# A change to a kernel

A Trainium2 kernel in raw Bass. Each change is traced through the code before it is run; then its result is given, and at the end why.

## The inputs

From the reference program:

~~~python
kernel_name = 'mk_conv_seq_d4_conv_nchw512_r2_d4b286'
~~~

The reference program's inputs, by name, type and shape:

~~~text
x: float32 [1, 256, 32, 32]
L0_conv_w_qkv: float32 [384, 256]
L0_conv_w_proj: float32 [256, 128]
L0_conv_b_proj: float32 [256]
L0_conv_pos_bias: float32 [1, 8, 16, 16]
L0_conv_gamma: float32 [256]
L0_conv_beta: float32 [256]
L1_conv_gn_gamma: float32 [256]
L1_conv_gn_beta: float32 [256]
L1_conv_wq: float32 [256, 256]
L1_conv_bq: float32 [256]
L1_conv_wk: float32 [256, 256]
L1_conv_bk: float32 [256]
L1_conv_wv: float32 [256, 256]
L1_conv_bv: float32 [256]
L1_conv_wo: float32 [256, 256]
L1_conv_bo: float32 [256]
L2_conv_gamma: float32 [256]
L2_conv_beta: float32 [256]
L2_conv_w_qkv: float32 [768, 256]
L2_conv_b_qkv: float32 [768]
L2_conv_w_proj: float32 [256, 256]
L2_conv_b_proj: float32 [256]
L3_conv_Wq: float32 [128, 256]
L3_conv_bq: float32 [128]
L3_conv_Wk: float32 [128, 256]
L3_conv_bk: float32 [128]
L3_conv_Wv: float32 [256, 256]
L3_conv_bv: float32 [256]
L3_conv_Ws: float32 [32, 256]
L3_conv_bs: float32 [32]
L3_conv_We: float32 [32, 256]
L3_conv_be: float32 [32]
~~~

## The kernel

This version passes the check below. Parts that the changes do not touch are left out, as marked.

~~~python
from contextlib import ExitStack
import concourse.bass as bass
from concourse import mybir
F32 = mybir.dt.float32
F32R = mybir.dt.float32r
ALU = mybir.AluOpType
ACT = mybir.ActivationFunctionType
AX = mybir.AxisListType
P = 128
C = 256
KC = C // P
N = 1024
HALF = 512
NH = 8
TILES = N // P
DP = 32
LEAD = (16, 12, 12)
LAG = 2
STEPS = NH * TILES
E_BUFS = 4
LAYERS = 3
HEAD_DIM = (16, 32, 32)
POS_ROWS = 4
SPLIT_ROWS = tuple(3 * d + (POS_ROWS if d == 16 else 0) for d in HEAD_DIM)
SHIFT_ROW = P - 2
RING = 3
REC_PARTS = 8
NORM_GROUP = 8
EPS_LN = 1e-5
EPS_GN = (None, 1e5, 1e-5)
L3_COLS = 128 + 128 + 256 + 32
L3_DIM = 32
RES = 16
W_COLS = (3 * 128 + C, 4 * C, 4 * C)
def attention_chain(nc, x, w0, w1, w2, w3, pos_bias, cols, row3, out):
    ctx = ExitStack()
    with ctx:
        def sb(name, shape, dt=F32):
            return ctx.enter_context(nc.sbuf_tensor(name, shape, dt))
        def sem(name):
            return ctx.enter_context(nc.semaphore(name))
        X = sb("X", [P, KC, N])
        XN = sb("XN", [P, KC, N])
# ... lines 44 to 48 left out
        q_stack = sb("q_stack", [P, NH, N], F32R)
        k_stack = sb("k_stack", [P, NH, N], F32R)
        V = sb("V", [P, TILES, NH * DP])
        E = sb("E", [P, E_BUFS, N])
        ones = sb("ones", [P, P])
        att = sb("att", [P, KC, N])
        pv_sb = sb("pv_sb", [P, 2, HALF])
        den_sb = sb("den_sb", [P, 2, HALF])
        rec_sb = sb("rec_sb", [P, HALF])
        W = [sb(f"W{l}", [P, KC, W_COLS[l]]) for l in range(LAYERS)]
        W3 = sb("W3", [P, KC, L3_COLS + L3_DIM])
        col = sb("col", [P, 40])
        max16 = sb("max16", [P, 2, 2 * TILES])
        negmax = sb("negmax", [P, 2, TILES])
        mH = sb("mH", [TILES, 2, P], F32R)
        mL = sb("mL", [TILES, 2, P], F32R)
        ident = sb("ident", [P, P])
# ... lines 66 to 75 left out
        obias = sb("obias", [P, KC])
        eps = sb("eps", [P, 3])
        posH = sb("posH", [NH, N], F32R)
        posL = sb("posL", [NH, N], F32R)
        bias3 = sb("bias3", [P, L3_COLS])
        gate = sb("gate", [P, 4, TILES])
        energy = sb("energy", [P, 3, KC, L3_DIM])
        esum = sb("esum", [P, 3, KC])
        pos_v = E[0:NH, 1, 0:HALF].rearrange("p (y x) -> p y x", x=RES)
        pos_t = E[0:NH, 1, HALF:N].rearrange("p (y x) -> p y x", x=RES)
        pos_in = E[0:NH, 3, 0:RES * RES].rearrange("p (y x) -> p y x", x=RES)
        Ke = att[0:L3_DIM, 0, :]
        attT = att[0:L3_DIM, 1, 0:C]
        pos = att[0:NH, 0, :]
        QKV3 = E[:, :, :].rearrange("p a (b n) -> p (a b) n", n=HALF)
        QS3 = V[:, :, 0:L3_DIM]
        QK3 = V[:, :, P:2 * P]
        S = ctx.enter_context(nc.psum_tensor("S", [P, 2 * RING, HALF], F32))
        B = S[:, 0:RING, :]
        A = S[:, RING:2 * RING, :]
        PV = ctx.enter_context(nc.psum_tensor("PV", [P, HALF], F32))
        M = ctx.enter_context(nc.psum_tensor("M", [P, HALF], F32))
        B_PROJ, GAM, BET = [(0, 1), (12, 13), (24, 25)], [(2, 3), (14, 15), (26, 27)], [(4, 5), (16, 17), (28, 29)]
        BQ, BK, BV = [None, (6, 7), (18, 19)], [None, (8, 9), (20, 21)], [None, (10, 11), (22, 23)]
        BE = 30
        x_in, cols_in, w_in, w_v, pos_dma, row_in, out_dma = ([sem(f"x_in{i}") for i in range(2)], sem("cols_in"),
                                                         [sem(f"w_in{l}") for l in range(4)], sem("w_v"),
                                                         sem("pos_dma"), sem("row_in"), sem("out_dma"))
        const_set, ones_set, v_ones = sem("const_set"), sem("ones_set"), sem("v_ones")
        pool_chain, dve_chain, act_chain = sem("pool_chain"), sem("dve_chain"), sem("act_chain")
# ... lines 106 to 118 left out
        out_done, x_ready = sem("out_done"), sem("x_ready")
        stats_in, stat_ready, stat_done = sem("stats_in"), sem("stat_ready"), sem("stat_done")
        sd_ready = sem("sd_ready")
        vb_done = sem("vb_done")
        ln_in, ln_done, sq_ready = sem("ln_in"), sem("ln_done"), sem("sq_ready")
        rstd_ready, ln_scaled, ln_out, eps_read = sem("rstd_ready"), sem("ln_scaled"), sem("ln_out"), sem("eps_read")
        t_done, t_used, qs_ready, en_done, gate_sums, max_ready = sem("t_done"), sem("t_used"), sem("qs_ready"), sem("en_done"), sem("gate_sums"), sem("max_ready")
        attn3, at_done, at_used, ke_done, ke_used, vo_done, fin_ready = (sem("attn3"), sem("at_done"), sem("at_used"),
            sem("ke_done"), sem("ke_used"), sem("vo_done"), sem("fin_ready"))
        UNITS = [[("q", 0, 0), ("q", 0, 1), ("k", 0, 0), ("k", 0, 1), ("v", 0, 4), ("v", 4, 4)]]
        for _ in range(2):
            UNITS.append([("q", 0, 0), ("q", 0, 1), ("k", 0, 0), ("k", 0, 1)] + [("v", t, 2) for t in (0, 2, 4, 6)]
                         + [("q", 1, 0), ("q", 1, 1), ("k", 1, 0), ("k", 1, 1)])
        UNIT0 = [sum(len(u) for u in UNITS[:l]) for l in range(LAYERS)]
        QK0 = [sum(sum(x[0] != "v" for x in u) for u in UNITS[:l]) for l in range(LAYERS)]
        def qk_index(l, n):
            return QK0[l] + sum(x[0] != "v" for x in UNITS[l][:n])
        LATE = [{}, {8: 8, 9: 9, 10: 10, 11: 11}, {8: 8, 9: 9, 10: 10, 11: 11}]
        STACK_DMAS = 6
        def stack_count(l):
            return 16 * STACK_DMAS * (l + 1)
        REC_LAYER = 3 * REC_PARTS + 3
        def rec_count(l, h):
            return l * REC_LAYER + (REC_PARTS * (h // 2 + 1) if h < 6 else 3 * REC_PARTS + (1 if h == 6 else 3))
        def score_unit(i):
            return i // (2 * TILES), i // 2 % TILES, i % 2
        ROWS_STEP = (2, 4, 4)
        p0 = SPLIT_ROWS[0] - POS_ROWS
        UNIT_ORDER = (0, 2, 1, 3)
        QUARTER = HALF // 2
        block = ctx.enter_context(nc.Block())
        def head_source(l, h):
            return (0, 16 * h) if l == 0 else (h // 4, DP * (h % 4))
        def load_stack(eng, l, h, operands="qk"):
            c, p = head_source(l, h)
            rows = HEAD_DIM[l]
            for name in operands:
                stack, parts = (q_stack, (qH, qH, qL)) if name == "q" else (k_stack, (kH, kL, kH))
                for blk, src in enumerate(parts):
                    eng.dma_start(stack[rows * blk:rows * (blk + 1), h, :].bitcast(F32),
                                  src[p:p + rows, c, :].bitcast(F32)).then_inc(stack_dma[h], 16)
        @block.sync
        def _(sp):
            sp.dma_start(W[0][:, :, 0:2 * P], w0[:, :, 0:2 * P]).then_inc(w_in[0], 16)
            for half in range(2):
                sp.dma_start(X[:, :, HALF * half:HALF * (half + 1)],
                             x[:, :, HALF * half:HALF * (half + 1)].rearrange("c p n -> p c n")).then_inc(x_in[half], 16)
            sp.dma_start(W[0][:, :, 2 * P:], w0[:, :, 2 * P:]).then_inc(w_v, 16)
            sp.dma_start(W[1][:, :, :], w1).then_inc(w_in[1], 16)
            sp.dma_start(W[2][:, :, :], w2).then_inc(w_in[2], 16)
            sp.dma_start(W3[:, :, :], w3).then_inc(w_in[3], 16)
            sp.dma_start(bias3[:, :], row3.to_broadcast([P, L3_COLS])).then_inc(row_in, 16)
            for part, src in enumerate((posH, posL)):
                sp.wait_ge(pos_ready, part + 1)
                if part == 0:
                    sp.wait_ge(stacks_clear, 3)
                for dst, r in ((q_stack, p0 + 2 + part), (k_stack, p0 + part)):
                    sp.dma_start(dst[r:r + 1, :, :].bitcast(F32), src[:, :].bitcast(F32)).then_inc(pos_rows, 16)
            def shift_rows(l, h):
                n = l * NH + h
                sp.wait_ge(rows_used, 2 * (n + 1))
                for r, src in ((0, mH), (1, mL)):
                    row = SHIFT_ROW + r
                    sp.dma_start(q_stack[row:row + 1, h, :].bitcast(F32)
                                 .rearrange("o (t c) -> o t c", t=TILES),
                                 src[:, n % 2, :].bitcast(F32)).then_inc(shift_dma[n % 2], 16)
            for l in range(LAYERS):
                if l:
                    sp.wait_ge(b_done, 2 * STEPS * l)
                for part, name in enumerate("qk"):
                    sp.wait_ge(split_ready, QK0[l] + 2 * (part + 1))
                    load_stack(sp, l, 0, name)
                load_stack(sp, l, 1)
                for h in range(NH):
                    if h + 2 == 4 and l:
                        sp.wait_ge(split_ready, QK0[l] + 8)
                    if h + 2 < NH:
                        load_stack(sp, l, h + 2)
                    shift_rows(l, h)
            for n in range(4):
                sp.wait_ge(fin_ready, n + 1)
                sp.dma_start(out[n // 2, :, HALF * (n % 2):HALF * (n % 2 + 1)],
                             XN[:, n // 2, HALF * (n % 2):HALF * (n % 2 + 1)]).then_inc(out_dma, 16)
            sp.wait_ge(out_dma, 64)
        @block.gpsimd
        def _(pool):
            pool.dma_start(pos_in[:, :, :], pos_bias[0]).then_inc(pos_dma, 16)
            pool.memset(ones[:, :], 1.0).then_inc(ones_set, 1)
            pool.memset(k_stack[:, :, :].bitcast(F32), 0.0).then_inc(stacks_clear, 1)
            pool.memset(ident[:, :], 0.0).then_inc(pool_chain, 1)
            pool.memset(group_avg[:, :], 1.0 / NORM_GROUP).then_inc(pool_chain, 1)
            pool.memset(chan_avg[:, :], 1.0 / C).then_inc(const_set, 1)
            pool.memset(gather[:, :], 0.0).then_inc(pool_chain, 1)
            pool.memset(eps[:, 0:1], EPS_LN).then_inc(const_set, 1)
            pool.memset(eps[:, 1:2], EPS_GN[1]).then_inc(const_set, 1)
            pool.memset(eps[:, 2:3], EPS_GN[2]).then_inc(const_set, 1)
            pool.wait_ge(pool_chain, 3)
            pool.affine_select(out=ident[:, :], in_=ident[:, :], compare_op=ALU.not_equal, fill=1.0, base=0,
                               pattern=[[-1, P]], channel_multiplier=1).then_inc(const_set, 1)
            for par in range(2):
                for part in range(2):
                    out_cols = gather[:, 64 * part:64 * (part + 1)].rearrange("p (g j) -> p g j", j=DP)
                    pool.affine_select(out=out_cols, in_=out_cols, compare_op=ALU.not_equal, fill=1.0,
                                       base=-64 * par - DP // 2 * part, pattern=[[-DP, 2], [part - 1, DP]],
                                       channel_multiplier=1).then_inc(pool_chain, 1)
                if par == 0:
                    pool.wait_ge(pool_chain, 5)
            pool.memset(spare[:, 0:1], 0.0).then_inc(const_set, 1)
            ga = group_avg[:, :].rearrange("p (g j) -> p g j", j=NORM_GROUP)
            pool.affine_select(out=ga, in_=ga, compare_op=ALU.is_ge, fill=0.0, base=0,
                               pattern=[[-NORM_GROUP, P // NORM_GROUP], [0, NORM_GROUP]],
                               channel_multiplier=1).then_inc(pool_chain, 1)
            pool.wait_ge(pool_chain, 8)
            pool.affine_select(out=ga, in_=ga, compare_op=ALU.is_ge, fill=0.0, base=NORM_GROUP - 1,
                               pattern=[[NORM_GROUP, P // NORM_GROUP], [0, NORM_GROUP]],
                               channel_multiplier=-1).then_inc(const_set, 1)
            pool.memset(V[:, :, :], 1.0).then_inc(v_ones, 1)
            pool.wait_ge(stacks_clear, 3)
            for dst, r in ((q_stack, p0), (k_stack, p0 + 2), (k_stack, SHIFT_ROW)):
                pool.dma_start(dst[r:r + 2, :, :].bitcast(F32), ones[:, :]).then_inc(one_rows_in, 16)
            for l in range(LAYERS):
                for unit in LATE[l].values():
                    kind, c, half = UNITS[l][unit]
                    i, cols_ = qk_index(l, unit), slice(HALF * half, HALF * (half + 1))
                    pool.wait_ge(proj_used, UNIT0[l] + unit + 1)
                    pool.wait_ge(split_ready, i)
                    pool.tensor_tensor((qL if kind == "q" else kL)[:, c, cols_], q_full[:, i % 4, :],
                                       (qH if kind == "q" else kH)[:, c, cols_].bitcast(F32),
                                       ALU.subtract).then_inc(split_ready, 1)
                for h in range(NH):
                    n = l * NH + h
                    r = 64 * (h % 2)
                    last = h == NH - 1
                    if last:
                        pool.wait_ge(rec_ready, rec_count(l, h) - 1)
                    else:
                        pool.wait_ge(rec_ready, rec_count(l, h))
                    if h == 0 and l:
                        pool.wait_ge(out_done, 4 * l)
                    wide = QUARTER if last else HALF
                    for half in range(2):
                        src = slice(r + DP * half, r + DP * half + DP)
                        pool.tensor_tensor(att[DP * (h % 4):DP * (h % 4) + DP, h // 4, HALF * half:HALF * half + wide],
                                           pv_sb[src, h // 2 % 2, 0:wide], rec_sb[src, 0:wide], ALU.mult).then_inc(att_ready, 1)
        @block.scalar
        def _(act):
# ... lines 265 to 269 left out
            def link(ins):
                chain[0] += 1
                ins.then_inc(act_chain, 1)
                act.wait_ge(act_chain, chain[0])
# ... lines 274 to 302 left out
            def probabilities(l, i):
                h, t, half = score_unit(i)
                g, v = l * STEPS + i // 2, 2 * l * STEPS + i
                if g >= E_BUFS and half == 0:
                    act.wait_ge(pv_done, g + 1 - E_BUFS)
                act.wait_ge(b_done, v + 1)
                act.activation(E[:, g % E_BUFS, HALF * half:HALF * (half + 1)], B[:, v % RING, :],
                               ACT.Exp).then_inc(e_ready, 1)
            def sums_out(h):
                act.wait_ge(pv_done, TILES * (h + 1))
                if h:
                    act.wait_ge(gathered, h)
                act.activation(sums_sb[:, :], PV[:, :], ACT.Copy).then_inc(sums_ready, 1)
            def pv_out(l, h):
                n = l * NH + h
# ... lines 318 to 329 left out
                slot = h // 2 % 2
                act.activation(den_sb[r:r + 64, slot, :], bank[64:128, :], ACT.Copy).then_inc(pv_used, 1)
                act.activation(pv_sb[r:r + 64, slot, :], bank[0:64, :], ACT.Copy).then_inc(pv_used, 1)
            for l in range(LAYERS):
                if l == 1:
                    for i, u in enumerate(UNIT_ORDER):
                        cs = slice(HALF * (u % 2), HALF * (u % 2 + 1))
                        act.wait_ge(ln_in, i + 1)
                        act.activation(XN[:, u // 2, cs], att[:, u // 2, cs], ACT.Square).then_inc(sq_ready, 1)
                    act.wait_ge(ln_done, 3)
                    act.activation(rstd8[:, 0, :], M[:, 8:8 + TILES], ACT.Sqrt, bias=eps[:, 0:1]).then_inc(sd_ready, 1)
                    for i, u in enumerate(UNIT_ORDER):
                        c, cs = u // 2, slice(HALF * (u % 2), HALF * (u % 2 + 1))
                        act.wait_ge(ln_scaled, i + 1)
                        act.activation(X[:, c, cs], X[:, c, cs], ACT.Identity, scale=col[:, GAM[0][c]:GAM[0][c] + 1],
                                       bias=col[:, BET[0][c]:BET[0][c] + 1]).then_inc(ln_out, 1)
                if l:
                    act.wait_ge(stat_done, 2 * l)
                    act.activation(gsmall[:, 4, :], M[:, 4:6], ACT.Sqrt,
                                   bias=eps[:, l:l + 1]).then_inc(sd_ready, 1)
                    act.activation(spare[:, 1:2], eps[:, 0:1], ACT.Exp).then_inc(eps_read, 1)
                    act.wait_ge(qbias_set, l)
                for n in range(len(UNITS[l])):
# ... lines 353 to 368 left out
                if l < 2:
                    if l == 0:
                        act.wait_ge(const_set, 7)
                    else:
                        act.wait_ge(eps_read, 2)
                    act.activation(spare[:, 0:1], eps[:, 0:1], ACT.Sqrt).then_inc(eps_read, 1)
            act.wait_ge(row_in, 16)
            for c in range(2):
                act.wait_ge(ke_done, c + 1)
                act.activation(Ke[:, HALF * c:HALF * (c + 1)], S[0:L3_DIM, 2 + 3 * c, :], ACT.Identity,
                               bias=col[0:L3_DIM, BE:BE + 1]).then_inc(ke_used, 1)
            act.wait_ge(gate_sums, TILES)
            act.activation(gate[:, 1, :], gate[:, 0, :], ACT.Exp, scale=-1.0 / 128).then_inc(sd_ready, 1)
            act.wait_ge(max_ready, 1)
            for c in range(KC):
                act.activation(energy[:, 0, c, :], M[:, L3_DIM * c:L3_DIM * (c + 1)], ACT.Exp,
                               bias=esum[:, 0, c:c + 1], accum_out=esum[:, 1, c:c + 1]).then_inc(sd_ready, 1)
        @block.vector
        def _(dve):
            chain = [0]
            def link(ins):
                chain[0] += 1
                ins.then_inc(dve_chain, 1)
                dve.wait_ge(dve_chain, chain[0])
            dve.memset(q_stack[:, 0:NH // 2, :].bitcast(F32), 0.0).then_inc(stacks_clear, 1)
            dve.wait_ge(pos_dma, 16)
            pv_rows = pos_v[:, :, :].rearrange("p (y two) x -> p y two x", two=2)
# ... lines 396 to 412 left out
            dve.wait_ge(pos_ready, 1)
            dve.tensor_tensor(posL[:, :], pos, posH[:, :].bitcast(F32), ALU.subtract).then_inc(pos_ready, 1)
            dve.wait_ge(cols_in, 16)
            def split(l, n):
                kind, c, half = UNITS[l][n]
                i = qk_index(l, n)
                cols_ = slice(HALF * half, HALF * (half + 1))
                dve.wait_ge(proj_used, UNIT0[l] + n + 1)
                if n not in LATE[l].values():
                    dve.tensor_copy((qH if kind == "q" else kH)[:, c, cols_], q_full[:, i % 4, :]).then_inc(high_ready, 1)
                    dve.wait_ge(high_ready, 4 * l + n + 1)
                dve.tensor_tensor((qL if kind == "q" else kL)[:, c, cols_], q_full[:, i % 4, :],
                                  (qH if kind == "q" else kH)[:, c, cols_].bitcast(F32),
                                  ALU.subtract).then_inc(split_ready, 1)
            def maxima(l, i):
                h, t, half = score_unit(i)
# ... lines 429 to 432 left out
                dve.tensor_reduce(max16[:, n % 2, half * TILES + t:half * TILES + t + 1],
                                  A[:, u % RING, :], AX.X, ALU.max, negate=True).then_inc(a_used, 1)
                if t == TILES - 1 and half == 1:
                    dve.wait_ge(a_used, u + 1)
# ... lines 437 to 440 left out
            def max_rows(l, h):
                n = l * NH + h
                dve.wait_ge(rows_done, n + 1)
                if n >= 2:
                    dve.wait_ge(shift_dma[n % 2], 32 * (n // 2))
                dve.tensor_copy(mH[:, n % 2, :], M[0:TILES, 0:P]).then_inc(rows_used, 1)
                dve.wait_ge(rows_used, 2 * n + 1)
                dve.tensor_tensor(mL[:, n % 2, :], M[0:TILES, 0:P], mH[:, n % 2, :].bitcast(F32),
                                  ALU.subtract).then_inc(rows_used, 1)
            def reciprocals(l, pair, part):
                n = l * NH + 2 * pair
                if part == 0:
                    dve.wait_ge(pv_used, 2 * (n + 2))
                    dve.wait_ge(att_ready, 2 * n)
                    if l and pair == 0:
                        dve.wait_ge(att_tail, 2 * l)
                cs = slice(HALF // REC_PARTS * part, HALF // REC_PARTS * (part + 1))
                dve.reciprocal(rec_sb[:, cs], den_sb[:, pair % 2, cs]).then_inc(rec_ready, 1)
# ... lines 459 to 496 left out
            def unit_stats(u):
                dve.bn_stats(stats[:, u // 2, u % 2, :],
                             X[:, u // 2, HALF * (u % 2):HALF * (u % 2 + 1)]).then_inc(stats_in, 1)
            for l in range(LAYERS):
# ... lines 501 to 530 left out
                for i, u in enumerate(UNIT_ORDER):
# ... lines 532 to 534 left out
                    dve.scalar_tensor_tensor(out=X[:, c, cs], in0=S[:, u, :], scalar=obias[:, c:c + 1],
                                             in1=X[:, c, cs], op0=ALU.add, op1=ALU.add).then_inc(x_ready, 1)
                    if l == 1 and i:
                        dve.wait_ge(x_ready, 4 * l + i)
                        unit_stats(UNIT_ORDER[i - 1])
                dve.wait_ge(x_ready, 4 * (l + 1))
                if l == 1:
                    unit_stats(UNIT_ORDER[3])
                if l == 0:
                    for i, u in enumerate(UNIT_ORDER):
                        c, half = u // 2, u % 2
                        cs = slice(HALF * half, HALF * (half + 1))
                        dve.wait_ge(ln_done, half + 1)
                        dve.tensor_tensor(att[:, c, cs], X[:, c, cs], S[:, 4 + half, :], ALU.subtract).then_inc(ln_in, 1)
                    dve.wait_ge(sd_ready, 1)
                    dve.reciprocal(rstd8[:, 1, :], rstd8[:, 0, :]).then_inc(rstd_ready, 1)
                    dve.wait_ge(ln_in, 4)
                    for i, u in enumerate(UNIT_ORDER):
                        c, half = u // 2, u % 2
                        cs = slice(HALF * half, HALF * (half + 1))
                        dve.wait_ge(ln_done, 4 + half)
                        dve.tensor_tensor(X[:, c, cs], att[:, c, cs], B[:, half, :], ALU.mult).then_inc(ln_scaled, 1)
                        if i >= 2:
                            dve.wait_ge(ln_out, i - 1)
                            unit_stats(UNIT_ORDER[i - 2])
                    for i in (2, 3):
                        dve.wait_ge(ln_out, i + 1)
                        unit_stats(UNIT_ORDER[i])
            dve.wait_ge(row_in, 16)
            for t in range(TILES):
                b = t % 2
                dve.wait_ge(t_done, t + 1)
                dve.tensor_tensor(QKV3[:, t, :], B[:, b, :], bias3[:, 0:HALF], ALU.add).then_inc(dve_chain, 1)
                chain[0] += 1
                dve.tensor_tensor(QS3[:, t, :], A[:, b, 0:L3_DIM], bias3[:, HALF:L3_COLS],
                                  ALU.add).then_inc(t_used, 1)
                dve.wait_ge(dve_chain, chain[0])
                link(dve.tensor_tensor(QK3[:, t, :], QKV3[:, t, 0:P], QKV3[:, t, P:2 * P], ALU.mult))
                dve.tensor_reduce(gate[:, 0, t:t + 1], QK3[:, t, :], AX.X, ALU.add).then_inc(gate_sums, 1)
            dve.wait_ge(sd_ready, 4)
            link(dve.tensor_scalar(gate[:, 2, :], gate[:, 1, :], 1.0, None, ALU.add))
            link(dve.reciprocal(gate[:, 3, :], gate[:, 2, :]))
            for t in range(TILES):
                dve.tensor_scalar(QS3[:, t, :], QS3[:, t, :], gate[:, 3, t:t + 1], None,
                                  ALU.mult).then_inc(qs_ready, 1)
            dve.wait_ge(en_done, 1)
            dve.tensor_reduce(esum[:, 0, :], M[:, 0:KC * L3_DIM].rearrange("p (c d) -> p c d", c=KC), AX.X, ALU.max,
                              negate=True).then_inc(max_ready, 1)
            dve.wait_ge(sd_ready, 6)
            link(dve.reciprocal(esum[:, 2, :], esum[:, 1, :]))
            for c in range(KC):
                dve.tensor_scalar(energy[:, 1, c, :], energy[:, 0, c, :], esum[:, 2, c:c + 1], None,
                                  ALU.mult).then_inc(attn3, 1)
            dve.wait_ge(at_done, 1)
            dve.tensor_copy(attT[:, :], M[0:L3_DIM, 0:C]).then_inc(at_used, 1)
            for u in range(4):
                c, half = u // 2, u % 2
                cs = slice(HALF * half, HALF * (half + 1))
                dve.wait_ge(vo_done, u + 1)
                dve.tensor_tensor(XN[:, c, cs], S[:, u, :], X[:, c, cs], ALU.add).then_inc(fin_ready, 1)
        @block.tensor
        def _(pe):
            def keep_warm(n):
                for _ in range(n):
                    pe.matmul(PV[:, 0:P], ones[:, :], ones[:, :], start=True, stop=True)
            def projection(l, n, chunks=range(KC)):
                kind, c, half = UNITS[l][n]
                u = UNIT0[l] + n
# ... lines 603 to 620 left out
                if KC - 1 in chunks:
                    mm.then_inc(proj_done, 1)
            def scores_for_max(l, i):
                h, t, half = score_unit(i)
                u = 2 * l * STEPS + i
                if t == 0 and half == 0:
                    pe.wait_ge(stack_dma[h], stack_count(l))
                if u >= RING:
                    pe.wait_ge(a_used, u - RING + 1)
                pe.matmul(A[:, u % RING, :], q_stack[0:SHIFT_ROW, h, P * t:P * (t + 1)],
                          k_stack[0:SHIFT_ROW, h, HALF * half:HALF * (half + 1)],
                          start=True, stop=True).then_inc(a_done, 1)
            def transpose_max(l, h):
                n = l * NH + h
                pe.wait_ge(negmax_ready, n + 1)
                if n:
                    pe.wait_ge(rows_used, 2 * n)
                if l == 0 and h >= 3:
                    pe.wait_ge(pv_used, 2 * (h - 2))
                pe.transpose(M[0:TILES, 0:P], negmax[:, n % 2, :], ident[:, :]).then_inc(rows_done, 1)
            def scores(l, i):
                h, t, half = score_unit(i)
                v = 2 * l * STEPS + i
                if t == 0 and half == 0:
                    n = l * NH + h
                    pe.wait_ge(shift_dma[n % 2], 32 * (n // 2 + 1))
                if v >= RING:
                    pe.wait_ge(e_ready, v - RING + 1)
                pe.matmul(B[:, v % RING, :], k_stack[:, h, P * t:P * (t + 1)],
                          q_stack[:, h, HALF * half:HALF * (half + 1)],
                          start=True, stop=True).then_inc(b_done, 1)
            def values(l, s):
                g, h, t = l * STEPS + s, s // TILES, s % TILES
# ... lines 654 to 676 left out
            def gather_sums(h):
                pe.wait_ge(sums_ready, h + 1)
                pe.wait_ge(rows_used, 2 * min(h + 3, NH))
                if h:
                    pe.wait_ge(pv_used, 2 * h)
                pe.matmul(M[:, :], gather[:, :], sums_sb[:, :], start=True, stop=True).then_inc(gathered, 1)
            pe.wait_ge(ones_set, 1)
            keep_warm(18)
            for l in range(LAYERS):
# ... lines 686 to 741 left out
                if l:
                    for c in range(KC):
                        for kc in range(KC):
                            mm = pe.matmul(M[:, c:c + 1], W[l][:, kc, wo + P * c:wo + P * (c + 1)],
                                           col[:, BV[l][kc]:BV[l][kc] + 1], start=(kc == 0), stop=(kc == KC - 1))
                    mm.then_inc(vb_done, 1)
                pe.wait_ge(e_ready, 2 * STEPS * (l + 1))
                pe.wait_ge(a_used, 2 * STEPS * (l + 1))
                for kc in range(KC):
# ... lines 751 to 753 left out
                    for u in UNIT_ORDER:
# ... lines 755 to 757 left out
                        if kc == KC - 1:
                            mm.then_inc(out_done, 1)
                if l == 0:
                    for half in range(2):
                        pe.wait_ge(x_ready, 2 * (half + 1))
                        for kc in range(KC):
                            mm = pe.matmul(S[:, 4 + half, :], chan_avg[:, :], X[:, kc, HALF * half:HALF * (half + 1)],
                                           start=(kc == 0), stop=(kc == KC - 1))
                        mm.then_inc(ln_done, 1)
                    for t in range(TILES):
                        if t % 4 == 0:
                            pe.wait_ge(sq_ready, 2 + 2 * (t // 4))
                        for kc in range(KC):
                            mm = pe.matmul(M[:, 8 + t:9 + t], XN[:, kc, P * t:P * (t + 1)], chan_avg[:, 0:1],
                                           start=(kc == 0), stop=(kc == KC - 1))
                    mm.then_inc(ln_done, 1)
                    pe.wait_ge(rstd_ready, 1)
                    for t in range(TILES):
                        mm = pe.matmul(B[:, t // 4, P * (t % 4):P * (t % 4 + 1)],
                                       rstd8[:, 1, t:t + 1].to_broadcast([P, P]), ident[:, :], start=True, stop=True)
                        if t % 4 == 3:
                            mm.then_inc(ln_done, 1)
            pe.wait_ge(w_in[3], 16)
            pe.wait_ge(x_ready, 4 * LAYERS)
            for c in range(2):
                for kc in range(KC):
                    mm = pe.matmul(S[0:L3_DIM, 2 + 3 * c, :], W3[:, kc, L3_COLS:L3_COLS + L3_DIM],
                                   X[:, kc, HALF * c:HALF * (c + 1)], start=(kc == 0), stop=(kc == KC - 1))
                mm.then_inc(ke_done, 1)
            for t in range(TILES):
                b = t % 2
                if t >= 2:
                    pe.wait_ge(t_used, t - 1)
                for kc in range(KC):
                    pe.matmul(B[:, b, :], X[:, kc, P * t:P * (t + 1)], W3[:, kc, 0:HALF],
                              start=(kc == 0), stop=(kc == KC - 1))
                for kc in range(KC):
                    mm = pe.matmul(A[:, b, 0:L3_DIM], X[:, kc, P * t:P * (t + 1)], W3[:, kc, HALF:L3_COLS],
                                   start=(kc == 0), stop=(kc == KC - 1))
                mm.then_inc(t_done, 1)
            for c in range(KC):
                for t in range(TILES):
                    if c == 0:
                        pe.wait_ge(qs_ready, t + 1)
                    mm = pe.matmul(M[:, L3_DIM * c:L3_DIM * (c + 1)], QKV3[:, t, 256 + P * c:256 + P * (c + 1)],
                                   QS3[:, t, :], start=(t == 0), stop=(t == TILES - 1))
            mm.then_inc(en_done, 1)
            for c in range(KC):
                pe.wait_ge(attn3, c + 1)
                mm = pe.transpose(M[0:L3_DIM, P * c:P * (c + 1)], energy[:, 1, c, :], ident[:, :])
            mm.then_inc(at_done, 1)
            pe.wait_ge(at_used, 1)
            pe.wait_ge(ke_used, 2)
            for u in range(4):
                c, half = u // 2, u % 2
                pe.matmul(S[:, u, :], attT[:, P * c:P * (c + 1)], Ke[:, HALF * half:HALF * (half + 1)],
                          start=True, stop=True).then_inc(vo_done, 1)
def kernel(**inputs):
    import numpy as np
    from concourse import bacc
    from concourse.bass_utils import run_bass_kernel_spmd
    g = {k: np.ascontiguousarray(v) for k, v in inputs.items()}
    def chunks(w):
        return np.ascontiguousarray(w.reshape(KC, P, -1).transpose(1, 0, 2))
    wp0 = np.zeros((NH, DP, C), np.float32)
    wp0[:, 0:16] = g["L0_conv_w_proj"].T.reshape(NH, 16, C)
    w0 = chunks(np.concatenate([g["L0_conv_w_qkv"].T, wp0.reshape(NH * DP, C)], 1))
    w1 = chunks(np.concatenate([g[f"L1_conv_w{n}"].T for n in "qkvo"], 1))
    w2 = chunks(np.concatenate([g["L2_conv_w_qkv"].T, g["L2_conv_w_proj"].T], 1))
    w3 = chunks(np.concatenate([g[f"L3_conv_W{n}"].T for n in "qkvse"], 1))
    vectors = [g["L0_conv_b_proj"], g["L0_conv_gamma"], g["L0_conv_beta"],
               g["L1_conv_bq"], g["L1_conv_bk"], g["L1_conv_bv"],
               g["L1_conv_bo"], g["L1_conv_gn_gamma"], g["L1_conv_gn_beta"],
               g["L2_conv_b_qkv"][0:C], g["L2_conv_b_qkv"][C:2 * C], g["L2_conv_b_qkv"][2 * C:],
               g["L2_conv_b_proj"], g["L2_conv_gamma"], g["L2_conv_beta"]]
    cols = np.zeros((P, 40), np.float32)
    for i, v in enumerate(vectors):
        cols[:, 2 * i:2 * i + 2] = v.reshape(KC, P).T
    cols[0:L3_DIM, 30] = g["L3_conv_be"]
    row3 = np.concatenate([g[f"L3_conv_b{n}"] for n in "qkvs"])[None, :]
    arrays = {"x_in_dram": g["x"].reshape(KC, P, N), "w0_dram": w0, "w1_dram": w1, "w2_dram": w2, "w3_dram": w3,
              "pos_dram": g["L0_conv_pos_bias"], "cols_dram": cols, "row3_dram": row3}
    nc = bacc.Bacc("TRN2", target_bir_lowering=False, num_devices=1)
    args = [nc.dram_tensor(n, a.shape, mybir.dt.from_np(a.dtype), kind="ExternalInput").ap() for n, a in arrays.items()]
    out = nc.dram_tensor("out_dram", (KC, P, N), F32, kind="ExternalOutput").ap()
    attention_chain(nc, *args, out)
    r = run_bass_kernel_spmd(nc, [arrays], core_ids=[0])
    return r.results[0]["out_dram"].reshape(1, C, 32, 32)
~~~

## The check

Each version is built for the chip and then run in the instruction-level simulator with its race detector on. The run must end, and the outputs must be finite and agree with the reference within bounds. A version can fail by a data race, a semaphore race, a deadlock, NaN or inf, wrong values, a read of memory that it has not written, or a refusal by the build. The simulator fills memory that was never written with NaN and refuses most reads of bytes that still belong to an earlier tile.

## Change 1, to the kernel above

~~~diff
--- before.py
+++ after.py
@@ -28,8 +28,10 @@
 NORM_GROUP = 8
 EPS_LN = 1e-5
 EPS_GN = (None, 1e5, 1e-5)
-L3_COLS = 128 + 128 + 256 + 32
 L3_DIM = 32
+L3_QKS = 128 + 128 + L3_DIM
+L3_COLS = L3_QKS + C
+L3_STACK = 3 * L3_DIM
 RES = 16
 W_COLS = (3 * 128 + C, 4 * C, 4 * C)
 def attention_chain(nc, x, w0, w1, w2, w3, pos_bias, cols, row3, out):
@@ -56,7 +58,7 @@
         den_sb = sb("den_sb", [P, 2, HALF])
         rec_sb = sb("rec_sb", [P, HALF])
         W = [sb(f"W{l}", [P, KC, W_COLS[l]]) for l in range(LAYERS)]
-        W3 = sb("W3", [P, KC, L3_COLS + L3_DIM])
+        W3 = sb("W3", [P, KC, L3_COLS + L3_STACK])
         col = sb("col", [P, 40])
         max16 = sb("max16", [P, 2, 2 * TILES])
         negmax = sb("negmax", [P, 2, TILES])
@@ -79,17 +81,23 @@
         posL = sb("posL", [NH, N], F32R)
         bias3 = sb("bias3", [P, L3_COLS])
         gate = sb("gate", [P, 4, TILES])
-        energy = sb("energy", [P, 3, KC, L3_DIM])
+        energy = sb("energy", [P, KC, L3_DIM])
+        fold = sb("fold", [P, L3_DIM])
+        G_sb = sb("G_sb", [P, 3 * L3_DIM])
         esum = sb("esum", [P, 3, KC])
         pos_v = E[0:NH, 1, 0:HALF].rearrange("p (y x) -> p y x", x=RES)
         pos_t = E[0:NH, 1, HALF:N].rearrange("p (y x) -> p y x", x=RES)
         pos_in = E[0:NH, 3, 0:RES * RES].rearrange("p (y x) -> p y x", x=RES)
-        Ke = att[0:L3_DIM, 0, :]
-        attT = att[0:L3_DIM, 1, 0:C]
         pos = att[0:NH, 0, :]
-        QKV3 = E[:, :, :].rearrange("p a (b n) -> p (a b) n", n=HALF)
-        QS3 = V[:, :, 0:L3_DIM]
-        QK3 = V[:, :, P:2 * P]
+        XT = E[:, :, :].rearrange("p a n -> p (a n)")[:, 0:TILES * (C + 1)].rearrange("p (t c) -> p t c", t=TILES)
+        QK = V
+        QK_prod = pv_sb[:, :, :].rearrange("p a (t d) -> p (a t) d", d=P)
+        QS = att[:, 0, 0:TILES * L3_DIM].rearrange("p (t d) -> p t d", t=TILES)
+        Ke = att[L3_DIM:2 * L3_DIM, 1, :]
+        G_parts = den_sb[:, 0, 0:C + 1]
+        soft = rec_sb[:, 0:KC * L3_STACK].rearrange("p (c r d) -> p c r d", c=KC, r=3)
+        ke_stack = q_stack[0:L3_STACK, 0, :]
+        at_stack = q_stack[0:L3_STACK, 1, 0:C]
         S = ctx.enter_context(nc.psum_tensor("S", [P, 2 * RING, HALF], F32))
         B = S[:, 0:RING, :]
         A = S[:, RING:2 * RING, :]
@@ -122,9 +130,13 @@
         vb_done = sem("vb_done")
         ln_in, ln_done, sq_ready = sem("ln_in"), sem("ln_done"), sem("sq_ready")
         rstd_ready, ln_scaled, ln_out, eps_read = sem("rstd_ready"), sem("ln_scaled"), sem("ln_out"), sem("eps_read")
-        t_done, t_used, qs_ready, en_done, gate_sums, max_ready = sem("t_done"), sem("t_used"), sem("qs_ready"), sem("en_done"), sem("gate_sums"), sem("max_ready")
-        attn3, at_done, at_used, ke_done, ke_used, vo_done, fin_ready = (sem("attn3"), sem("at_done"), sem("at_used"),
-            sem("ke_done"), sem("ke_used"), sem("vo_done"), sem("fin_ready"))
+        t_done, t_used, xt_done, xt_used = sem("t_done"), sem("t_used"), sem("xt_done"), sem("xt_used")
+        gate_sums, gate_exp, qs_ready, fold_set = sem("gate_sums"), sem("gate_exp"), sem("qs_ready"), sem("fold_set")
+        parts_done, parts_used, G_done, G_used = sem("parts_done"), sem("parts_used"), sem("G_done"), sem("G_used")
+        en_done, max_ready, en_exp, soft_ready = sem("en_done"), sem("max_ready"), sem("en_exp"), sem("soft_ready")
+        at_done, at_ready, ke_done, ke_used, ke_ready = (sem("at_done"), sem("at_ready"), sem("ke_done"), sem("ke_used"),
+                                                         sem("ke_ready"))
+        vo_done, fin_dve, fin_act = sem("vo_done"), sem("fin_dve"), sem("fin_act")
         UNITS = [[("q", 0, 0), ("q", 0, 1), ("k", 0, 0), ("k", 0, 1), ("v", 0, 4), ("v", 4, 4)]]
         for _ in range(2):
             UNITS.append([("q", 0, 0), ("q", 0, 1), ("k", 0, 0), ("k", 0, 1)] + [("v", t, 2) for t in (0, 2, 4, 6)]
@@ -133,7 +145,7 @@
         QK0 = [sum(sum(x[0] != "v" for x in u) for u in UNITS[:l]) for l in range(LAYERS)]
         def qk_index(l, n):
             return QK0[l] + sum(x[0] != "v" for x in UNITS[l][:n])
-        LATE = [{}, {8: 8, 9: 9, 10: 10, 11: 11}, {8: 8, 9: 9, 10: 10, 11: 11}]
+        LATE = [{}, {2: 8, 5: 9, 8: 10, 10: 11}, {2: 8, 5: 9, 8: 10, 10: 11}]
         STACK_DMAS = 6
         def stack_count(l):
             return 16 * STACK_DMAS * (l + 1)
@@ -144,6 +156,7 @@
             return i // (2 * TILES), i // 2 % TILES, i % 2
         ROWS_STEP = (2, 4, 4)
         p0 = SPLIT_ROWS[0] - POS_ROWS
+        FINAL = (0, 1, 3, 4)
         UNIT_ORDER = (0, 2, 1, 3)
         QUARTER = HALF // 2
         block = ctx.enter_context(nc.Block())
@@ -196,7 +209,7 @@
                         load_stack(sp, l, h + 2)
                     shift_rows(l, h)
             for n in range(4):
-                sp.wait_ge(fin_ready, n + 1)
+                sp.wait_ge(fin_act if n % 2 else fin_dve, n // 2 + 1)
                 sp.dma_start(out[n // 2, :, HALF * (n % 2):HALF * (n % 2 + 1)],
                              XN[:, n // 2, HALF * (n % 2):HALF * (n % 2 + 1)]).then_inc(out_dma, 16)
             sp.wait_ge(out_dma, 64)
@@ -372,17 +385,28 @@
                     else:
                         act.wait_ge(eps_read, 2)
                     act.activation(spare[:, 0:1], eps[:, 0:1], ACT.Sqrt).then_inc(eps_read, 1)
-            act.wait_ge(row_in, 16)
-            for c in range(2):
-                act.wait_ge(ke_done, c + 1)
-                act.activation(Ke[:, HALF * c:HALF * (c + 1)], S[0:L3_DIM, 2 + 3 * c, :], ACT.Identity,
-                               bias=col[0:L3_DIM, BE:BE + 1]).then_inc(ke_used, 1)
+            act.activation(XT[:, :, C:C + 1], ones[:, 0:TILES].rearrange("p (t o) -> p t o", o=1), ACT.Copy).then_inc(xt_used, 1)
+            for t in range(TILES):
+                act.wait_ge(xt_done, t + 1)
+                act.activation(XT[:, t, 0:C], A[:, t % 2, 0:C], ACT.Copy).then_inc(xt_used, 1)
             act.wait_ge(gate_sums, TILES)
-            act.activation(gate[:, 1, :], gate[:, 0, :], ACT.Exp, scale=-1.0 / 128).then_inc(sd_ready, 1)
+            act.activation(gate[:, 1, :], gate[:, 0, :], ACT.Exp, scale=-1.0 / 128).then_inc(gate_exp, 1)
+            def key_out(half):
+                cs = slice(HALF * half, HALF * (half + 1))
+                act.wait_ge(ke_done, half + 1)
+                act.activation(Ke[:, cs], S[L3_DIM:2 * L3_DIM, 2 + 3 * half, :], ACT.Identity,
+                               bias=col[L3_DIM:2 * L3_DIM, BE:BE + 1]).then_inc(ke_used, 1)
+                act.activation(ke_stack[:, cs], S[0:L3_STACK, 2 + 3 * half, :], ACT.Identity,
+                               bias=col[0:L3_STACK, BE:BE + 1]).then_inc(ke_used, 1)
+            key_out(0)
+            key_out(1)
             act.wait_ge(max_ready, 1)
             for c in range(KC):
-                act.activation(energy[:, 0, c, :], M[:, L3_DIM * c:L3_DIM * (c + 1)], ACT.Exp,
-                               bias=esum[:, 0, c:c + 1], accum_out=esum[:, 1, c:c + 1]).then_inc(sd_ready, 1)
+                act.activation(energy[:, c, :], M[:, P + L3_DIM * c:P + L3_DIM * (c + 1)], ACT.Exp,
+                               bias=esum[:, 0, c:c + 1], accum_out=esum[:, 1, c:c + 1]).then_inc(en_exp, 1)
+            for u in (1, 3):
+                act.wait_ge(vo_done, u + 1)
+                act.activation(XN[:, u // 2, HALF:N], S[:, FINAL[u], :], ACT.Copy).then_inc(fin_act, 1)
         @block.vector
         def _(dve):
             chain = [0]
@@ -561,37 +585,53 @@
                         dve.wait_ge(ln_out, i + 1)
                         unit_stats(UNIT_ORDER[i])
             dve.wait_ge(row_in, 16)
+            dve.tensor_reduce(fold[:, :], ident[:, :].rearrange("p (g d) -> p d g", d=L3_DIM), AX.X, ALU.add).then_inc(fold_set, 1)
             for t in range(TILES):
                 b = t % 2
                 dve.wait_ge(t_done, t + 1)
-                dve.tensor_tensor(QKV3[:, t, :], B[:, b, :], bias3[:, 0:HALF], ALU.add).then_inc(dve_chain, 1)
+                dve.tensor_tensor(QK[:, t, :], B[:, b, 0:2 * P], bias3[:, 0:2 * P], ALU.add).then_inc(dve_chain, 1)
                 chain[0] += 1
-                dve.tensor_tensor(QS3[:, t, :], A[:, b, 0:L3_DIM], bias3[:, HALF:L3_COLS],
+                dve.tensor_tensor(QS[:, t, :], B[:, b, 2 * P:L3_QKS], bias3[:, 2 * P:L3_QKS],
                                   ALU.add).then_inc(t_used, 1)
                 dve.wait_ge(dve_chain, chain[0])
-                link(dve.tensor_tensor(QK3[:, t, :], QKV3[:, t, 0:P], QKV3[:, t, P:2 * P], ALU.mult))
-                dve.tensor_reduce(gate[:, 0, t:t + 1], QK3[:, t, :], AX.X, ALU.add).then_inc(gate_sums, 1)
-            dve.wait_ge(sd_ready, 4)
+                link(dve.tensor_tensor(QK_prod[:, t, :], QK[:, t, 0:P], QK[:, t, P:2 * P], ALU.mult))
+                dve.tensor_reduce(gate[:, 0, t:t + 1], QK_prod[:, t, :], AX.X, ALU.add).then_inc(gate_sums, 1)
+            dve.wait_ge(gate_exp, 1)
             link(dve.tensor_scalar(gate[:, 2, :], gate[:, 1, :], 1.0, None, ALU.add))
             link(dve.reciprocal(gate[:, 3, :], gate[:, 2, :]))
-            for t in range(TILES):
-                dve.tensor_scalar(QS3[:, t, :], QS3[:, t, :], gate[:, 3, t:t + 1], None,
-                                  ALU.mult).then_inc(qs_ready, 1)
+            dve.wait_ge(t_used, TILES)
+            dve.tensor_tensor(QS, QS, gate[:, 3, :].rearrange("p (t o) -> p t o", o=1).to_broadcast([P, TILES, L3_DIM]),
+                              ALU.mult).then_inc(qs_ready, 1)
+            dve.wait_ge(parts_done, 1)
+            dve.tensor_copy(G_parts, PV[:, 0:C + 1]).then_inc(parts_used, 1)
+            def key_low(half):
+                cs = slice(HALF * half, HALF * (half + 1))
+                mid = slice(L3_DIM, 2 * L3_DIM)
+                dve.wait_ge(ke_used, 2 * (half + 1))
+                dve.tensor_tensor(ke_stack[mid, cs], Ke[:, cs], ke_stack[mid, cs].bitcast(F32),
+                                  ALU.subtract).then_inc(ke_ready, 1)
+            dve.wait_ge(G_done, 1)
+            dve.tensor_copy(G_sb[:, 0:2 * L3_DIM], M[:, 0:2 * L3_DIM]).then_inc(G_used, 1)
+            dve.tensor_copy(G_sb[0:1, 2 * L3_DIM:], M[0:1, 2 * L3_DIM:3 * L3_DIM]).then_inc(G_used, 1)
             dve.wait_ge(en_done, 1)
-            dve.tensor_reduce(esum[:, 0, :], M[:, 0:KC * L3_DIM].rearrange("p (c d) -> p c d", c=KC), AX.X, ALU.max,
+            dve.tensor_reduce(esum[:, 0, :], M[:, P:P + KC * L3_DIM].rearrange("p (c d) -> p c d", c=KC), AX.X, ALU.max,
                               negate=True).then_inc(max_ready, 1)
-            dve.wait_ge(sd_ready, 6)
+            key_low(0)
+            dve.wait_ge(en_exp, 2)
             link(dve.reciprocal(esum[:, 2, :], esum[:, 1, :]))
             for c in range(KC):
-                dve.tensor_scalar(energy[:, 1, c, :], energy[:, 0, c, :], esum[:, 2, c:c + 1], None,
-                                  ALU.mult).then_inc(attn3, 1)
+                dve.tensor_scalar(soft[:, c, :, :], energy[:, c:c + 1, :].to_broadcast([P, 3, L3_DIM]), esum[:, 2, c:c + 1],
+                                  None, ALU.mult).then_inc(soft_ready, 1)
+            key_low(1)
             dve.wait_ge(at_done, 1)
-            dve.tensor_copy(attT[:, :], M[0:L3_DIM, 0:C]).then_inc(at_used, 1)
-            for u in range(4):
-                c, half = u // 2, u % 2
-                cs = slice(HALF * half, HALF * (half + 1))
+            dve.tensor_copy(at_stack, M[0:L3_STACK, C:2 * C]).then_inc(at_ready, 1)
+            dve.wait_ge(at_ready, 1)
+            low = slice(2 * L3_DIM, L3_STACK)
+            dve.tensor_tensor(at_stack[low, :], M[low, C:2 * C], at_stack[low, :].bitcast(F32),
+                              ALU.subtract).then_inc(at_ready, 1)
+            for u in (0, 2):
                 dve.wait_ge(vo_done, u + 1)
-                dve.tensor_tensor(XN[:, c, cs], S[:, u, :], X[:, c, cs], ALU.add).then_inc(fin_ready, 1)
+                dve.tensor_copy(XN[:, u // 2, 0:HALF], S[:, FINAL[u], :]).then_inc(fin_dve, 1)
         @block.tensor
         def _(pe):
             def keep_warm(n):
@@ -777,41 +817,71 @@
                                        rstd8[:, 1, t:t + 1].to_broadcast([P, P]), ident[:, :], start=True, stop=True)
                         if t % 4 == 3:
                             mm.then_inc(ln_done, 1)
+            def keys(half, kc):
+                mm = pe.matmul(S[0:L3_STACK, 2 + 3 * half, :], W3[:, kc, L3_COLS:L3_COLS + L3_STACK],
+                               X[:, kc, HALF * half:HALF * (half + 1)], start=(kc == 0), stop=(kc == KC - 1))
+                if kc == KC - 1:
+                    mm.then_inc(ke_done, 1)
+            def residual(u):
+                pe.matmul(S[:, FINAL[u], :], ident[:, :], X[:, u // 2, HALF * (u % 2):HALF * (u % 2 + 1)],
+                          start=True, stop=False)
             pe.wait_ge(w_in[3], 16)
-            pe.wait_ge(x_ready, 4 * LAYERS)
-            for c in range(2):
-                for kc in range(KC):
-                    mm = pe.matmul(S[0:L3_DIM, 2 + 3 * c, :], W3[:, kc, L3_COLS:L3_COLS + L3_DIM],
-                                   X[:, kc, HALF * c:HALF * (c + 1)], start=(kc == 0), stop=(kc == KC - 1))
-                mm.then_inc(ke_done, 1)
             for t in range(TILES):
                 b = t % 2
+                if t % 4 == 0:
+                    pe.wait_ge(x_ready, 4 * LAYERS - (2 if t == 0 else 0))
                 if t >= 2:
                     pe.wait_ge(t_used, t - 1)
                 for kc in range(KC):
-                    pe.matmul(B[:, b, :], X[:, kc, P * t:P * (t + 1)], W3[:, kc, 0:HALF],
-                              start=(kc == 0), stop=(kc == KC - 1))
-                for kc in range(KC):
-                    mm = pe.matmul(A[:, b, 0:L3_DIM], X[:, kc, P * t:P * (t + 1)], W3[:, kc, HALF:L3_COLS],
+                    mm = pe.matmul(B[:, b, 0:L3_QKS], X[:, kc, P * t:P * (t + 1)], W3[:, kc, 0:L3_QKS],
                                    start=(kc == 0), stop=(kc == KC - 1))
                 mm.then_inc(t_done, 1)
+                if t >= 2:
+                    pe.wait_ge(xt_used, t)
+                for kc in range(KC):
+                    mm = pe.transpose(A[:, b, P * kc:P * (kc + 1)], X[:, kc, P * t:P * (t + 1)], ident[:, :])
+                mm.then_inc(xt_done, 1)
+            for kc in range(KC):
+                keys(0, kc)
+            pe.wait_ge(qs_ready, 1)
+            pe.wait_ge(xt_used, TILES + 1)
+            for t in range(TILES):
+                r = L3_DIM * (t % 4)
+                mm = pe.matmul(PV[r:r + L3_DIM, 0:C + 1], QS[:, t, :], XT[:, t, :], start=(t < 4), stop=(t >= 4))
+            mm.then_inc(parts_done, 1)
+            keys(1, 0)
+            pe.wait_ge(parts_used, 1)
+            pe.wait_ge(fold_set, 1)
+            for kc in range(KC):
+                pe.matmul(M[:, L3_DIM * kc:L3_DIM * (kc + 1)], G_parts[:, P * kc:P * (kc + 1)], fold[:, :],
+                          start=True, stop=True)
+            pe.matmul(M[0:1, 2 * L3_DIM:3 * L3_DIM], G_parts[:, C:C + 1], fold[:, :],
+                      start=True, stop=True).then_inc(G_done, 1)
+            keys(1, 1)
+            pe.wait_ge(G_used, 2)
             for c in range(KC):
-                for t in range(TILES):
-                    if c == 0:
-                        pe.wait_ge(qs_ready, t + 1)
-                    mm = pe.matmul(M[:, L3_DIM * c:L3_DIM * (c + 1)], QKV3[:, t, 256 + P * c:256 + P * (c + 1)],
-                                   QS3[:, t, :], start=(t == 0), stop=(t == TILES - 1))
+                out_cols = M[:, P + L3_DIM * c:P + L3_DIM * (c + 1)]
+                for kc in range(KC):
+                    pe.matmul(out_cols, W3[:, kc, L3_QKS + P * c:L3_QKS + P * (c + 1)],
+                              G_sb[:, L3_DIM * kc:L3_DIM * (kc + 1)], start=(kc == 0), stop=False)
+                mm = pe.matmul(out_cols, bias3[0:1, L3_QKS + P * c:L3_QKS + P * (c + 1)], G_sb[0:1, 2 * L3_DIM:],
+                               start=False, stop=True)
             mm.then_inc(en_done, 1)
+            pe.wait_ge(t_used, TILES)
+            for u in range(2):
+                residual(u)
+            pe.wait_ge(soft_ready, KC)
             for c in range(KC):
-                pe.wait_ge(attn3, c + 1)
-                mm = pe.transpose(M[0:L3_DIM, P * c:P * (c + 1)], energy[:, 1, c, :], ident[:, :])
+                mm = pe.transpose(M[0:L3_STACK, C + P * c:C + P * (c + 1)], soft[:, c, :, :].rearrange("p r d -> p (r d)"), ident[:, :])
             mm.then_inc(at_done, 1)
-            pe.wait_ge(at_used, 1)
-            pe.wait_ge(ke_used, 2)
+            for u in range(2, 4):
+                residual(u)
+            pe.wait_ge(at_ready, 2)
+            pe.wait_ge(ke_ready, 2)
             for u in range(4):
                 c, half = u // 2, u % 2
-                pe.matmul(S[:, u, :], attT[:, P * c:P * (c + 1)], Ke[:, HALF * half:HALF * (half + 1)],
-                          start=True, stop=True).then_inc(vo_done, 1)
+                pe.matmul(S[:, FINAL[u], :], at_stack[:, P * c:P * (c + 1)], ke_stack[:, HALF * half:HALF * (half + 1)],
+                          start=False, stop=True).then_inc(vo_done, 1)
 def kernel(**inputs):
     import numpy as np
     from concourse import bacc
@@ -824,7 +894,7 @@
     w0 = chunks(np.concatenate([g["L0_conv_w_qkv"].T, wp0.reshape(NH * DP, C)], 1))
     w1 = chunks(np.concatenate([g[f"L1_conv_w{n}"].T for n in "qkvo"], 1))
     w2 = chunks(np.concatenate([g["L2_conv_w_qkv"].T, g["L2_conv_w_proj"].T], 1))
-    w3 = chunks(np.concatenate([g[f"L3_conv_W{n}"].T for n in "qkvse"], 1))
+    w3 = chunks(np.concatenate([g[f"L3_conv_W{n}"].T for n in "qksveee"], 1))
     vectors = [g["L0_conv_b_proj"], g["L0_conv_gamma"], g["L0_conv_beta"],
                g["L1_conv_bq"], g["L1_conv_bk"], g["L1_conv_bv"],
                g["L1_conv_bo"], g["L1_conv_gn_gamma"], g["L1_conv_gn_beta"],
@@ -833,8 +903,8 @@
     cols = np.zeros((P, 40), np.float32)
     for i, v in enumerate(vectors):
         cols[:, 2 * i:2 * i + 2] = v.reshape(KC, P).T
-    cols[0:L3_DIM, 30] = g["L3_conv_be"]
-    row3 = np.concatenate([g[f"L3_conv_b{n}"] for n in "qkvs"])[None, :]
+    cols[0:L3_STACK, 30] = np.tile(g["L3_conv_be"], 3)
+    row3 = np.concatenate([g[f"L3_conv_b{n}"] for n in "qksv"])[None, :]
     arrays = {"x_in_dram": g["x"].reshape(KC, P, N), "w0_dram": w0, "w1_dram": w1, "w2_dram": w2, "w3_dram": w3,
               "pos_dram": g["L0_conv_pos_bias"], "cols_dram": cols, "row3_dram": row3}
     nc = bacc.Bacc("TRN2", target_bir_lowering=False, num_devices=1)
~~~

### Trace

1. The diff, hunk by hunk.
   - Constants: `L3_QKS` = 128+128+32 = 288, `L3_COLS` = 544, `L3_STACK` = 96. `W3` has 640 columns.
   - Buffers: `energy` shrinks; `fold` and `G_sb` are new. `XT` lies on `E`, `QK` on `V`, `QK_prod` on `pv_sb`, `QS` and `Ke` on `att`, `G_parts` on `den_sb`, `soft` on `rec_sb`, and `ke_stack`/`at_stack` on `q_stack`.
   - Semaphores: one new set replaces the layer-3 set.
   - `LATE` keys move to 2, 5, 8, 10. `FINAL` = (0,1,3,4).
   - sync: the output waits split into `fin_dve` and `fin_act`.
   - scalar: XT copies, gate Exp, key copies, energy Exp, two final copies.
   - vector: fold, QK/QS, gate, `G_parts`, `G_sb`, softmax, the low parts, two final copies.
   - tensor: `keys`, `residual`, the start wait on `x_ready`, transposes into A, partial sums in PV, the G path in M, final matmuls onto the residual.
   - host: `w3` order "qksveee", `row3` order "qksv", tiled `be`.

2. Layout. The weights "qksveee" have 128+128+32+256+96 = 640 columns, which equals `L3_COLS + L3_STACK`. `row3` "qksv" has 544, which equals `bias3`. The v slice starts at 288 in both. `XT` needs 8·257 = 2056 of 4096 elements. `QK_prod` is 2·512 = 8·128. `soft` needs 192 of 512. SBUF grows by 512 bytes (W3) + 128 (`fold`) + 384 (`G_sb`) − 512 (`energy`) = 512 bytes per partition; the total cannot be formed. These close.

3. `LATE`. The values are still units 8 to 11 in the same order, so the gpsimd loop is unchanged: it waits `proj_used` and `split_ready` i per unit. The keys are used in left-out lines (the callers of `projection`), so their spacing stays undetermined here.

4. Bank map of S. `B = S[:, 0:RING, :]` is banks 0–2 and `A = S[:, RING:2 * RING, :]` is banks 3–5. The new loop writes `B[:, b, 0:L3_QKS]`, banks 0 and 1, and transposes into `A[:, b, ...]`, banks 3 and 4. `keys` uses `2 + 3 * half`, banks 2 and 5. `FINAL` uses 0, 1, 3, 4. So keys and residuals do not overlap.

5. Who last read those banks? At the end of each layer vector runs `for i, u in enumerate(UNIT_ORDER)` with `in0=S[:, u, :]` and `.then_inc(x_ready, 1)`. The order is 0, 2, 1, 3. For layer 2 the counts are:
   - 9 after bank 0
   - 10 after bank 2
   - 11 after bank 1
   - 12 after bank 3

   The layer-0 waits `x_ready, 2 * (half + 1)` agree: the first two increments are the two half-0 units.

6. The new start wait is `pe.wait_ge(x_ready, 4 * LAYERS - (2 if t == 0 else 0))` under `t % 4 == 0`. At t=0 it asks for 10, and at t=4 for 12. Value 10 covers X columns 0–511 of both channel chunks, which tiles 0–3 read, so the X operand is ready. Does it also free the PSUM banks that these tiles write?

7. Tracing PE.
   - t=0: after `x_ready` ≥ 10, the matmuls write bank 0 (freed at 9). Then `pe.transpose(A[:, 0, ...])` writes S bank 3, columns 0–255. There is no `t_used` or `xt_used` wait, since both need t ≥ 2. Bank 3 is released only at 12.
   - t=1: `B[:, 1, 0:288]` writes bank 1, released at 11, again with no wait. The transposes write bank 4, which the final units do not use.
   - t=2: `t_used` ≥ 1 comes from vector after its whole layer loop, including `dve.wait_ge(x_ready, 4 * (l + 1))`, so from here bank 3 is free.

   Tiles 0 and 1 are therefore open.

8. Could another path order them? `w_in[3]` is only a load. PE's last waits in layer 2 before the projection are on `e_ready` and `a_used`. The projection's own lines are partly left out, but no wait inside it can follow the vector read of unit 3, because vector reads bank 3 only after PE has produced that unit. The lines just before vector's read (532–534) are left out; nothing on vector's side can hold PE, whose only gate after the projection is value 10. The replaced code asked for `4 * LAYERS` = 12 here, so the early gate is new. On every schedule nothing orders the bank-3 transposes after vector's read of `S[:, 3, :]`, nor the bank-1 matmuls after the read of `S[:, 1, :]`. The Trainium skill's PSUM page says a TensorE write beside a VectorE read on one bank and quadrant is a collision that the hardware does not arbitrate. Here it is also a write over bytes still to be read.

9. Remaining scalar work. The ones column is written to E slots 0–2 with no wait of its own. Scalar has already drained PV for the last heads, where `pv_out` waits are partly left out, so this remains undetermined. In the tile loop, `xt_used` is 1 from the ones copy plus one per tile, so `wait_ge(xt_used, t)` at t=2 means tile 0 is out. At the end TILES + 1 = 9 matches. `Ke`, `ke_stack` and both S reads stay within 32-aligned starts and follow `ke_done`.

10. Remaining vector work. `QK`, `QK_prod` and `QS` are first written after `t_done`, behind the PE matmuls that consumed V and att. `gate_exp`, `qs_ready`, `parts_used`, `G_used` (2), `soft_ready` (2), `ke_ready` (2) and `at_ready` (2) each match their waits. `G_parts`, `G_sb` and `at_stack` are written before PE reads them. The `key_low` inputs both start at partition 32, so no two SBUF inputs differ in quadrant.

11. Remaining tensor work. In PV, each of four quadrants has one start matmul (t<4) and one accumulating matmul (t≥4); the PSUM page says groups in different quadrants are independent. In M the G path uses columns 0–95, energy 128–191 and transposes 256–511. A start clears the bits of the whole bank, but the first energy group is finished before the second starts, so no open sum is lost. `residual` starts with `stop=False` and the final matmul continues with `start=False` in the same bank with nothing between there. `residual(0)` and `residual(1)` follow `t_used` ≥ 8 for banks 0 and 1. For banks 3 and 4 the earlier wait `xt_used` ≥ 9 closes it. The final copies, on vector for u 0 and 2 and scalar for u 1 and 3, read banks 0, 3 and 1, 4 after `vo_done`, while PE writes other banks.

12. Weighing. One defect is certain on every schedule: the relaxed `x_ready` gate at t=0 admits writes to S banks 3 and 1 while vector's reads of units 3 and 1 are unordered with them. It is met at the first tile of layer 3, and the counts found elsewhere agree. The race detector should report a PSUM write against a read between tensor and vector. The forecast is a data race.

Verdict before the run: it fails with a data race (chance of passing: 5 in 100).

### Result

The version failed with a data race.

~~~text
PsumBankConflict: PSUM bank conflict (core 0): DVE READ(S) and the earlier PE WRITE(S) both use PSUM bank 1, partitions 0-31, and nothing orders them: the earlier instruction is PE instruction #1674 and engine DVE is only synchronized with PE instructions through #1667.
Prior Instruction I-5876 :  PE Matmult out=[dt.float32@S_set+512:[[3072, 128], [1, 288]]] in=[dt.float32@W3_set+640:[[1280, 128], [1, 288]], dt.float32@X_set+1152:[[2048, 128], [1, 128]]] start_tensor_calc=False stop_tensor_calc=True tile_size=(128, 128) tile_position=(0, 0)  update:S[t_done]++1
Current Instruction I-2976 : DVE TensorScalarPtr wait:S[out_done]>=11 out=[dt.float32@X_set+512:[[2048, 128], [1, 512]]] in=[dt.float32@S_set+512:[[3072, 128], [1, 512]], dt.float32@obias_set:[[2, 128], [1, 1]], dt.float32@X_set+512:[[2048, 128], [1, 512]]] op0=AluOpType.add reverse0=False op1=AluOpType.add reverse1=False apply_transpose=False is_tensor_scalar_addr=False is_scalar_tensor_tensor=True is_tensor_tensor_scan=False negate_second_output=False  update:S[x_ready]++1
~~~

## Trying a fix

Step 7 found it: the prior PE Matmult is tile 1, `kc` = 1 (`X_set+1152`, `W3_set+640`), writing bank 1. The current DVE read of `S[:, 1, :]` awaits `out_done` 11 and raises `x_ready` to 11; PE has waited only for 10.

~~~diff
--- before.py
+++ after.py
@@ -839,4 +839,6 @@
                 if t >= 2:
                     pe.wait_ge(xt_used, t)
+                if t == 0:
+                    pe.wait_ge(x_ready, 4 * LAYERS)
                 for kc in range(KC):
                     mm = pe.transpose(A[:, b, P * kc:P * (kc + 1)], X[:, kc, P * t:P * (t + 1)], ident[:, :])
~~~

Tile 0's matmuls use bank 0, released at `x_ready` 9, so their early gate of 10 stays. The added wait for 12 precedes the bank 3 transposes and tile 1's bank 1 writes, covering both reads. It cannot deadlock: PE has already issued all the `out_done` increments that vector needs. The remaining risk is a hidden fault in the new layer-3 paths or in scalar's early ones column; their printed counts agree. Chance of passing: 84 in 100.

The patched version passed the check.

The pass confirms that a wait for `x_ready` 12 ahead of tile 0's transposes orders the reported pair and the bank 3 writes; the patched version was not run on a chip. It cures the fault. Given up is the early start of tile 0's transposes and of tile 1; only tile 0's two matmuls keep the gate of 10. Tiles 2 and 3 had no early start to lose, since their `t_used` waits already follow all of vector's reads of the final units. For the same reason the t=4 wait was redundant even before the patch. Another mend would place the early tiles in banks already released.

## Why change 1 failed

The rule is that a count frees only the PSUM banks whose reads precede it; a bank that is read later needs another wait before it is written. Before the change, the wait for `4 * LAYERS` stood ahead of every layer-3 matmul and so protected all four final units' banks.

A chip could be harmed: the Trainium skill's PSUM page says a TensorE write beside a VectorE read on one bank and quadrant is not arbitrated, and the bytes could be overwritten before they are read.

The trace in hindsight. Steps 5 to 8 decided it: value 10 leaves banks 1 and 3 unread, and tiles 0 and 1 have no other wait. Step 12's "met at the first tile of layer 3" holds for bank 3 but not for the reported pair, which is tile 1's. Tile 0's transposes into bank 3 are also unordered, but vector reads bank 1 before bank 3, so bank 1 is reported first.

The message names the wait that vector's read itself carries, `out_done`, beside which step 8 had left-out lines. Steps 3 and 9 left `LATE` and the `pv_out` waits open; the patched version leaves both as they were, and its simulator pass reports neither.

To carry over. When a start wait is lowered so that a new stage begins before the previous stage's reads are all done, list which buffers, here PSUM banks, each count releases. Check every buffer that the early trips write, as well as the operand they read, for that count or another wait that orders it.
